# A change to a kernel

A Trainium2 kernel in raw Bass. Each change is traced through the code before it is run; then its result is given, and at the end why.

## The inputs

From the reference program:

~~~python
kernel_name = 'mk_gnn_resnorm_d1_gnn_r8_e929a3'
~~~

The reference program's inputs, by name, type and shape:

~~~text
x: float32 [12500, 64]
src: int32 [412500]
dst: int32 [412500]
edge_attr_18: float32 [412500, 18]
L0_gnn_qkv_w: float32 [64, 128]
L0_gnn_qkv_b: float32 [128]
L0_gnn_k_rpe_w: float32 [18, 32]
L0_gnn_k_rpe_b: float32 [32]
L0_gnn_q_rpe_w: float32 [18, 32]
L0_gnn_q_rpe_b: float32 [32]
L0_gnn_v_rpe_w: float32 [18, 64]
L0_gnn_v_rpe_b: float32 [64]
~~~

## The kernel

This version passes the check below. Parts that the changes do not touch are left out, as marked.

~~~python
import math
from contextlib import ExitStack
import numpy as np
import concourse.bass as bass
from concourse import mybir
F32 = mybir.dt.float32
BF16 = mybir.dt.bfloat16
I32 = mybir.dt.int32
ALU = mybir.AluOpType
ACT = mybir.ActivationFunctionType
AX = mybir.AxisListType
P = 128
N, E = 12500, 412500
DIM, H, D = 64, 4, 8
DH, VD = H * D, DIM // H
ATTR = 18
NB = math.ceil(N / P)
NN = NB * P
CT = 4
CE = CT * P
NS = 2
HALF = 2
NCH = math.ceil(E / (CE * NS * HALF)) * NS * HALF
EP = NCH * CE
NT = NCH * CT
SC = NCH // NS
TURNS = SC // HALF
KV = DH + DIM
REC = KV + H
WP = 101
WG = NCH // WP
K_ROWS = CT * ATTR + 1
BIG = 1.0e30
S0 = 56
SP = 16
SUM = 4
RB = 4
GN = 14
SX = 16
RROWS = EP + S0 + SX
XG = 7
assert WP * WG == NCH and NCH % (NS * HALF) == 0 and NB % (2 * XG) == 0 and NT % (NS * 16) == 0 and NT // 32 % 2 == 1
def row_of(v):
    return v.rearrange("(a n) -> a n", a=1)
def gnn_kernel(nc, x, xT, src_lin, src_tiles, dst_lin, dst_tiles, attr, qkv_w, qkv_b, k_rpe_w, k_rpe_b,
               q_rpe_w, q_rpe_b, v_rpe_w, v_rpe_b, out):
    lo_dram = nc.dram_tensor("lo_dram", (NCH, CE), BF16, kind="Internal").ap()
    dl_dram = nc.dram_tensor("dl_dram", (NCH, CE), BF16, kind="Internal").ap()
    win_dram = nc.dram_tensor("win_dram", (NCH,), I32, kind="Internal").ap()
    over_dram = nc.dram_tensor("over_dram", (NCH,), F32, kind="Internal").ap()
    kv_dram = nc.dram_tensor("kv_dram", (NN, KV), F32, kind="Internal").ap()
    rec_dram = nc.dram_tensor("rec_dram", (RROWS, REC), F32, kind="Internal").ap()
    with ExitStack() as keep:
        def kept(name, shape, dt=F32):
            return keep.enter_context(nc.sbuf_tensor(name, shape, dt))
        T = dict(
# ... lines 57 to 69 left out
        T["lo_f"] = digits.enter_context(nc.sbuf_tensor("lo_f", [P, NT], F32))
        T["hi_f"] = digits.enter_context(nc.sbuf_tensor("hi_f", [P, NT], F32))
# ... lines 72 to 77 left out
def tables_stage(nc, T, xT, src_lin, src_tiles, dst_lin, qkv_w, qkv_b, k_rpe_w, k_rpe_b,
# ... lines 79 to 83 left out
    PER_TURN = 32
    GROUPS = ((0, 6), (6, 10), (16, 6), (22, 10))
    NG = len(GROUPS)
    COUNT_TURNS = NT // PER_TURN
    with ExitStack() as ctx:
        def sb(name, shape, dt=F32):
            return ctx.enter_context(nc.sbuf_tensor(name, shape, dt))
        def sem(name):
            return ctx.enter_context(nc.semaphore(name))
# ... lines 93 to 116 left out
        kvt = sb("kvt", [P, NB, KV])
        tail = sb("tail", [S0 + SX, REC])
        ps_hist = ctx.enter_context(nc.psum_tensor("ps_hist", [P, NS, 256], F32))
        ps_half = ctx.enter_context(nc.psum_tensor("ps_half", [P, 512], F32))
        ps_row = ctx.enter_context(nc.psum_tensor("ps_row", [P, 512], F32))
        ps_x = [ctx.enter_context(nc.psum_tensor(f"ps_x{i}", [P, 8, P], F32)) for i in range(2)]
# ... lines 123 to 179 left out
        def _(pool):
# ... lines 181 to 192 left out
            with pool.Fori(0, COUNT_TURNS) as it:
                for i in (1, 3):
                    first, n = GROUPS[i]
                    pool.wait_ge(hi_signs, NG * it + i + 1)
                    pool.tensor_tensor(above[i // 2][:, :, :],
                                       hi_f[:, bass.ds(PER_TURN * it + first, n)].unsqueeze(2).broadcast_to((P, n, NB + 1)),
                                       cols_half[:, :].unsqueeze(1).broadcast_to((P, n, NB + 1)),
                                       ALU.subtract).then_inc(subtracted, 1)
        @block.vector
        def _(dve):
# ... lines 203 to 213 left out
            def step(ins):
                nonlocal n
                n += 1
                ins.then_inc(steps, 1)
                dve.wait_ge(steps, n)
# ... lines 219 to 238 left out
            with dve.Fori(0, COUNT_TURNS) as it:
                for i, (first, n_tiles) in enumerate(GROUPS):
                    dve.wait_ge(tallied, NG * it + i + 1)
                    dve.tensor_tensor(h_lo[i][:, :, :], iota_row[:, :].unsqueeze(1).broadcast_to((P, n_tiles, P)),
                                      lo_f[:, bass.ds(PER_TURN * it + first, n_tiles)].unsqueeze(2).broadcast_to((P, n_tiles, P)),
                                      ALU.is_equal).then_inc(lo_rows, 1)
            dve.wait_ge(win_in, 32)
# ... lines 246 to 250 left out
            step(dve.tensor_sub(base[:, :, :], signs[:, :, 0:NB], signs[:, :, 1:NB + 1]))
            step(dve.tensor_single_scalar(base[:, :, :], base[:, :, :], 0.5, ALU.mult))
            step(dve.tensor_add(deg[:, :], base[:, 0, :], base[:, 1, :]))
            step(dve.tensor_tensor_scan(incl[:, :], ones[:, :], deg[:, :], 0.0, ALU.mult, ALU.add))
            sums = dve.tensor_sub(incl[:, 0:NB - 1], incl[:, 0:NB - 1], deg[:, 0:NB - 1])
            sums.then_inc(sums_made, 1)
# ... lines 257 to 282 left out
            def tally(it, streams):
                for i, (_, n_tiles) in enumerate(GROUPS):
                    pe.wait_ge(lo_rows, NG * it + i + 1)
                    pe.wait_ge(hi_signs, NG + NG * it + i + 1)
                    for k in range(n_tiles):
                        last = nc.tensor.matmul(ps_hist[:, streams[i], 0:NB + 1], h_lo[i][:, k, :], s_hi[i][:, k, :],
                                                start=False, stop=False, skip_group_check=True)
                    last.then_inc(tallied, 1)
# ... lines 291 to 300 left out
        def _(act):
            act.sem_inc(q_read, 2)
            act.sem_inc(hi_signs, NG)
            with act.Fori(0, NB // (2 * XG)) as it:
                for i in range(2):
                    act.wait_ge(x_done, 2 + 2 * it + i + 1)
                    act.activation(kvt[:, bass.ds((2 * it + i) * XG, XG), :], ps_x[i][:, 0:XG, DH:DH + KV], ACT.Copy).then_inc(kv_made, 1)
                    act.activation(q_tab[:, bass.ds((2 * it + i) * XG, XG), :], ps_x[i][:, 0:XG, 0:DH], ACT.Copy,
                                   scale=float(D) ** -0.5).then_inc(q_read, 1)
            act.wait_ge(half_made, 1)
            act.wait_ge(digits_made, 1)
            act.activation(ps_half[:, 0:NB + 1], cols_half[:, :], ACT.Copy).then_inc(half_copied, 1)
            act.wait_ge(half_copied, 1)
            with act.Fori(0, COUNT_TURNS) as it:
# ... lines 315 to 324 left out
def sort_stage(nc, T, attr, dst_tiles, lo_dram, dl_dram, kv_dram, rec_dram):
    iota_row, iota_f, iota_p, ident, later = (T[k] for k in ("iota_row", "iota_f", "iota_p", "ident", "later"))
    lo_f, hi_f, base, w_attr, win_row, flag = (T[k] for k in ("lo_f", "hi_f", "base", "w_attr", "win_row", "flag"))
    FEATURES = (0, 2)
    UNITS = [(u, s) for u in range(HALF) for s in range(NS)]
    with ExitStack() as ctx:
        def sb(name, shape, dt=F32):
            return ctx.enter_context(nc.sbuf_tensor(name, shape, dt))
        def sem(name):
            return ctx.enter_context(nc.semaphore(name))
        NU = len(UNITS)
# ... lines 336 to 355 left out
        def pb(name, shape):
            return ctx.enter_context(nc.psum_tensor(name, shape, F32))
# ... lines 358 to 378 left out
        LOADS = {False: 16 * 4, True: 16 * 2}
        def unit_chunk(it, u, s):
            return s * SC + it * HALF + u
        def turns(eng, turn):
            with eng.Fori(0, TURNS - 1) as it:
                turn(it, False)
            turn(TURNS - 1, True)
        def load_loop(sp, general):
            if general:
                sp.dma_start(dst_i[:, :], dst_tiles).then_inc(dst_in, 16)
            with sp.Fori(0, TURNS) as it:
                for c, (u, s) in enumerate(UNITS):
# ... lines 391 to 394 left out
                    sp.dma_start(lo_b[c][:, :], spread(lo_dram, chunk)).then_inc(loaded[c], 16)
                    if not general:
                        sp.dma_start(dst_b[c][:, :], spread(dl_dram, chunk)).then_inc(loaded[c], 16)
                        w = sp.value_load(win_row[0:1, bass.ds(chunk, 1)], min_val=0, max_val=NN - P)
                        sp.dma_start(kvw[c][:, :], kv_dram[bass.ds(w, P), :]).then_inc(loaded[c], 16)
        def send_loop(pool, general):
            def turn(it, first):
                for u in range(HALF):
                    for c in range(NS * u, NS * u + NS):
# ... lines 404 to 409 left out
                    for c in range(NS * u, NS * u + NS):
# ... lines 411 to 417 left out
                        if c:
                            pool.wait_ge(scattered[c - 1], 16 * CT * it + 16 * CT)
                            pool.sem_inc(units_free, 1)
                        elif not first:
                            pool.wait_ge(scattered[NU - 1], 16 * CT * it)
                            pool.sem_inc(units_free, 1)
            pool.sem_inc(units_free, NU)
            turn(0, True)
            with pool.Fori(1, TURNS) as it:
                turn(it, False)
            pool.wait_ge(scattered[NU - 1], 16 * CT * TURNS)
        def vector_loop(dve, general):
            def columns(it, u, s):
                c = NS * u + s
                half = HALF * it + u
                dve.wait_ge(loaded[c], LOADS[general] * it + LOADS[general])
                if not (isinstance(half, int) and half == 0):
                    dve.wait_ge(counted[s], 1 + CT * (half - 1))
                dve.tensor_scalar(lo_hotT[c][:, :], lo_b[c][:, :], iota_p[:, 0:1], None, ALU.is_equal).then_inc(lo_hotT_made, 1)
# ... lines 437 to 442 left out
            def rows(it, u, s):
                c = NS * u + s
                t = unit_chunk(it, u, s) * CT
                dve.tensor_tensor(lo_hot[c][:, :, :], iota_row[:, :].unsqueeze(1).broadcast_to((P, CT, P)),
                                  lo_f[:, bass.ds(t, CT)].unsqueeze(2).broadcast_to((P, CT, P)), ALU.is_equal)
                dve.tensor_tensor(hi_hot[c][:, :, :], iota_row[:, 0:NB].unsqueeze(1).broadcast_to((P, CT, NB)),
                                  hi_f[:, bass.ds(t, CT)].unsqueeze(2).broadcast_to((P, CT, NB)),
                                  ALU.is_equal).then_inc(hots_made, 1)
            def turn(it, last):
                for u in range(HALF):
                    half = HALF * it + u
                    def pick(m):
                        dve.wait_ge(looked, CT * half + m + 1)
                        for s in range(NS):
                            c = NS * u + s
                            dve.tensor_tensor_reduce(
                                out=picked[m % 2][s][:, :], in0=hi_hot[c][:, m, :],
                                in1=ps_look[m % 2][:, P * s:P * s + NB], scale=1.0, scalar=0.0, op0=ALU.mult,
                                op1=ALU.add, accum_out=place[c][:, m:m + 1]).then_inc(placed, 1)
                    nit, nu = (it, u + 1) if u + 1 < HALF else (it + 1, 0)
                    if not (last and nu == 0):
                        columns(nit, nu, 0)
                        pick(0)
# ... lines 466 to 474 left out
                    for s in range(NS):
                        c = NS * u + s
                        dve.wait_ge(kv_copied, NU * it + c + 1)
                        dve.tensor_tensor(qk[s][:, :, :], ps_feat[s][:, :, KV:KV + DH], recs[c][:, :, 0:DH],
                                          ALU.mult).then_inc(dotted, 1)
                    for s in range(NS):
                        c = NS * u + s
# ... lines 482 to 491 left out
            for s in range(NS):
                columns(0, 0, s)
                rows(0, 0, s)
            turns(dve, turn)
        def tensor_loop(pe, general):
            def match(it, u, m):
                half = HALF * it + u
                for s in range(NS):
                    pe.wait_ge(lo_hotT_made, NS * half + s + 1)
                if m or not isinstance(half, int) or half:
                    pe.wait_ge(masked, CT * half + m)
                nc.tensor.matmul(ps_eq[m % 2][:, 0:NS * P], ident_b[:, :], not_later[:, :, :], start=True, stop=False)
                for s in range(NS):
                    eT = lo_hotT[NS * u + s][:, P * m:P * (m + 1)]
                    last = nc.tensor.matmul(ps_eq[m % 2][:, P * s:P * (s + 1)], eT, eT, start=False, stop=(s == NS - 1))
                last.then_inc(matched, 1)
            def turn(it, last_turn):
                for u in range(HALF):
                    half = HALF * it + u
                    def attributes(s):
                        c = NS * u + s
                        pe.wait_ge(loaded[c], LOADS[general] * it + LOADS[general])
                        pe.wait_ge(recs_made, NS * half + s + 1)
                        nc.tensor.matmul(ps_feat[s][:, :, :], at[c][:, :], w_attr[:, :, :], start=True, stop=False)
                    def at_dst(s):
                        c = NS * u + s
                        if general:
                            pe.wait_ge(kv_got[c], 16 * CT * it + 16 * CT)
                        else:
                            pe.wait_ge(dst_hotT_made, NU * it + c + 1)
                        for j in range(CT):
                            hotT = ident[:, :] if general else dst_hotT[c][:, P * j:P * (j + 1)]
                            kv = kvg[c][:, j, :] if general else kvw[c][:, :]
                            last = nc.tensor.matmul(ps_feat[s][:, j, 0:KV], hotT, kv, start=False, stop=(j == CT - 1))
                        last.then_inc(feats, 1)
# ... lines 527 to 537 left out
                            if s == NS - 1:
                                last.then_inc(looked, 1)
                            nc.tensor.matmul(ps_cnt[s][:, 0:NB], lo_hot[c][:, m, :], hi_hot[c][:, m, :], start=False,
                                             stop=False, skip_group_check=True).then_inc(counted[s], 1)
                    nit, nu = (it, u + 1) if u + 1 < HALF else (it + 1, 0)
                    for m in range(CT):
                        if m + 1 < CT:
                            match(it, u, m + 1)
                        elif not (last_turn and nu == 0):
                            match(nit, nu, 0)
                        look(m)
                        if m in FEATURES:
                            attributes(FEATURES.index(m))
                            at_dst(FEATURES.index(m))
            match(0, 0, 0)
            turns(pe, turn)
        def scalar_loop(act, general):
            def earlier(half, m):
                act.wait_ge(matched, CT * half + m + 1)
                act.activation(same[m % 2][:, :, :], ps_eq[m % 2][:, 0:NS * P].rearrange("p (s e) -> p s e", s=NS),
                               ACT.Relu).then_inc(masked, 1)
            def turn(it, last):
                for u in range(HALF):
                    half = HALF * it + u
                    for m in range(CT):
                        if m + 1 < CT:
                            earlier(half, m + 1)
                        elif not (last and u == HALF - 1):
                            earlier(half + 1, 0)
                        if m - 1 in FEATURES:
                            s = FEATURES.index(m - 1)
                            c = NS * u + s
                            act.wait_ge(feats, NU + NU * it + c + 1)
                            act.wait_ge(units_free, NU * it + c + 1)
                            act.activation(recs[c][:, :, 0:KV], ps_feat[s][:, :, 0:KV], ACT.Copy).then_inc(kv_copied, 1)
                        for s in range(NS):
                            act.wait_ge(counted[s], 1 + CT * half + m + 1)
                            act.activation(free_rec[s][:, :], ps_cnt[s][:, 0:NB], ACT.Copy).then_inc(next_ready[s], 1)
            earlier(0, 0)
            turns(act, turn)
        def both_ways(eng, loop):
            general = eng.value_load(flag[0:1, 0:1], min_val=0, max_val=1)
            with eng.If(general < 1):
                loop(eng, False)
            with eng.Else():
                loop(eng, True)
        block = ctx.enter_context(nc.Block())
        @block.sync
        def _(sp):
            sp.wait_ge(ones_set, NU)
            both_ways(sp, load_loop)
        @block.gpsimd
        def _(pool):
            both_ways(pool, send_loop)
        @block.vector
        def _(dve):
            for s in range(NS):
                dve.tensor_single_scalar(not_later[:, s, :], later[:, :], -1.0, ALU.add).then_inc(consts, 1)
            dve.tensor_copy(ident_b[:, :], ident[:, :]).then_inc(consts, 1)
            for c in range(NU):
                dve.memset(at[c][:, :], 1.0).then_inc(ones_set, 1)
            dve.sem_inc(placed, 2 * NS)
            dve.sem_inc(recs_made, NS)
            both_ways(dve, vector_loop)
        @block.tensor
        def _(pe):
            for s in range(NS):
                pe.sem_inc(counted[s], 1)
            pe.sem_inc(feats, NU)
            pe.wait_ge(consts, NS + 1)
            for s in range(NS):
                nc.tensor.matmul(ps_cnt[s][:, 0:NB], ident[:, :], base[:, s, :], start=True, stop=False,
                                 skip_group_check=True)
            both_ways(pe, tensor_loop)
        @block.scalar
        def _(act):
            act.sem_inc(masked, 1)
            for s in range(NS):
                act.activation(free_rec[s][:, :], base[:, s, :], ACT.Copy).then_inc(next_ready[s], 1)
            both_ways(act, scalar_loop)
def spread(table, chunk):
    return table[bass.ds(chunk, 1), :].partition_broadcast(P).rearrange("p a e -> p (a e)")
def attend_stage(nc, T, x, rec_dram, out):
    iota_f, ident, q_tab, base, deg = (T[k] for k in ("iota_f", "ident", "q_tab", "base", "deg"))
    with ExitStack() as ctx:
        def sb(name, shape, dt=F32):
            return ctx.enter_context(nc.sbuf_tensor(name, shape, dt))
        def sem(name):
            return ctx.enter_context(nc.semaphore(name))
        def pb(name, shape):
            return ctx.enter_context(nc.psum_tensor(name, shape, F32))
        more_dram = nc.dram_tensor("more_dram", (NB,), I32, kind="Internal").ap()
        start_i = sb("start_i", [P, NB], I32)
        most = sb("most", [NB, 1])
        more_i = sb("more_i", [NB, 1], I32)
        more = sb("more", [1, NB], I32)
        next_x = sb("next_x", [P, NB])
        left = sb("left", [P, NB])
        y = sb("y", [P, NB, DIM])
        spread_out = sb("spread_out", [P, 2, DIM])
        idx = [sb(f"idx{i}", [P, 1], I32) for i in range(RB)]
        rec = [sb(f"rec{i}", [P, S0, REC]) for i in range(RB)]
        neg = [sb(f"neg{i}", [P, H]) for i in range(RB)]
        den = [sb(f"den{i}", [P, H]) for i in range(RB)]
        qk = [sb(f"qk_s{i}", [P, S0, DH]) for i in range(2)]
        msg = [sb(f"msg{i}", [P, S0, DIM]) for i in range(2)]
        beyond = [sb(f"beyond{i}", [P, S0]) for i in range(2)]
        past = [sb(f"past{i}", [P, S0]) for i in range(2)]
        known = [sb(f"known{i}", [P, H, S0]) for i in range(2)]
        acc = [sb(f"acc{i}", [P, DIM]) for i in range(2)]
        idx_x = sb("idx_x", [P, 1], I32)
        rec_x = sb("rec_x", [P, SX, REC])
        qk_x = sb("qk_x", [P, SX, DH])
        lg_x = sb("lg_x", [P, H, SX])
        past_x = sb("past_x", [P, SX])
        prob_x = sb("prob_x", [P, H, SX])
        msg_x = sb("msg_x", [P, SX, DIM])
        neg_x, fall, fall_e, den_x = (sb(k, [P, H]) for k in ("neg_x", "fall", "fall_e", "den_x"))
        acc_x = sb("acc_x", [P, DIM])
        minus_mean = sb("minus_mean", [P, NB])
        rstd = sb("rstd", [P, NB])
        eps = sb("eps", [P, 1])
        ps_q = [pb(f"ps_q{i}", [P, 512]) for i in range(2)]
        ps_lg = [pb(f"ps_lg{i}", [P, H, P]) for i in range(2)]
        ps_prob = [pb(f"ps_prob{i}", [P, H, P]) for i in range(2)]
        ps_sum = [pb(f"ps_sum{i}", [P, 2 * SUM, DIM]) for i in range(2)]
        ps_deg = ps_sum[1][0:NB, 0:2, :].rearrange("p s f -> p (s f)")
        x_in, deg_up, more_made, more_out, more_in = (sem(n) for n in ("xs_in", "deg_up", "more_made", "more_out", "more_in"))
        ends, eps_set, rooted, normed, y_out = sem("ends"), sem("eps_set"), sem("rooted"), sem("normed"), sem("y_out")
        averaged, squared, centred = sem("averaged"), sem("squared"), sem("centred")
        rec_in = [sem(f"rec_in{i}") for i in range(RB)]
        start_made, idx_made, q_up, qk_made, dotted_all, past_made, known_made, with_known, topped, expd, dve_spent, summed = (
            sem(n) for n in ("start_made", "idx_made", "q_up", "qk_made", "dotted_all", "past_made", "known_made", "with_known",
                             "topped", "expd", "dve_spent", "summed"))
        whole, den_safe, den_inv, scaled, added, beyond_made = (
            sem(n) for n in ("whole", "den_safe", "den_inv", "scaled", "added", "beyond_made"))
        xi_made, xr_in, x_maxed, x_expd, x_steps = (sem(n) for n in ("xi_made", "xr_in", "x_maxed", "x_expd", "x_steps"))
        gathers, masks = sem("gathers"), sem("masks")
        MORE = 16
        def steps(eng, step):
            for b in range(2):
                step(b, b, 0)
            with eng.Fori(0, (NB - 2 - RB) // RB) as it:
                for j in range(RB):
                    step(RB * it + 2 + j, 2 + j, it)
            for b in range(NB - RB, NB):
                step(b, b % RB, b // RB)
        def is_last(b, n):
            return isinstance(b, int) and b >= NB - n
        def is_first(b, n):
            return isinstance(b, int) and b < n
        def by_head(t):
            return t.rearrange("p (h d) -> p h d", h=H)
        def further(eng, b, passes, one):
            m = eng.value_load(more[0:1, bass.ds(b, 1)], min_val=0, max_val=EP)
            with eng.If(m > 0):
                with eng.Fori(0, m):
                    one(eng.snap(passes))
                    eng.reg_add(passes, passes, 1)
        def count(eng, name):
            passes = eng.alloc_register(name)
            eng.reg_mov(passes, 0)
            return passes
        block = ctx.enter_context(nc.Block())
        @block.sync
        def _(sp):
            sp.dma_start(y[:, :, :], x.rearrange("(b p) f -> p b f", p=P)).then_inc(x_in, 16)
            sp.wait_ge(more_made, 1)
            sp.dma_start(more_dram.rearrange("(b a) -> b a", a=1), more_i[:, :]).then_inc(more_out, 16)
            sp.wait_ge(more_out, 16)
            sp.dma_start(more[:, :], row_of(more_dram)).then_inc(more_in, 16)
            full = N // P
            for g in range(NB // GN):
                sp.wait_ge(normed, g + 1)
                b0, b1 = g * GN, min((g + 1) * GN, full)
                sp.dma_start(out[b0 * P:b1 * P, :].rearrange("(b p) f -> p b f", p=P), y[:, b0:b1, :]).then_inc(y_out, 16)
            sp.dma_start(out[full * P:N, :], y[0:N - full * P, full, :]).then_inc(y_out, 16)
            sp.wait_ge(y_out, 16 * (NB // GN + 1))
        @block.gpsimd
        def _(pool):
            def gather(r, b):
                pool.tensor_copy(idx[r][:, :], start_i[:, bass.ds(b, 1)]).then_inc(idx_made, 1)
                pool.wait_ge(idx_made, b + 1)
                pool.sem_inc(gathers, 1)
                pool.indirect_dma_start(rec[r][:, :, :].rearrange("p s f -> p (s f)"), None, rec_dram[:, :],
                                        bass.IndirectOffsetOnAxis(idx[r][:, 0:1], 0)).then_inc(rec_in[r], 16)
            def edge_part(r, b, turn):
                i = r % 2
                if not is_first(b, 2):
                    pool.wait_ge(with_known, b - 1)
                pool.tensor_tensor(beyond[i][:, :], iota_f[:, 0:S0], deg[:, bass.ds(b, 1)].broadcast_to((P, S0)),
                                   ALU.subtract).then_inc(beyond_made, 1)
                pool.wait_ge(beyond_made, b + 1)
                pool.sem_inc(masks, 1)
                pool.tensor_scalar(past[i][:, :], beyond[i][:, :], 0.0, -BIG, ALU.is_ge, ALU.mult).then_inc(past_made, 1)
                pool.wait_ge(rec_in[r], 16 * turn + 16)
                pool.wait_ge(past_made, b + 1)
                pool.tensor_tensor(known[i][:, :, :].rearrange("p h s -> p s h"), rec[r][:, :, KV:REC],
                                   past[i][:, :].unsqueeze(2).broadcast_to((P, S0, H)), ALU.add).then_inc(known_made, 1)
            def add_on(b, j):
                r, i = j % RB, j % 2
                row = y[:, bass.ds(b, 1), :].rearrange("p a f -> p (a f)")
                pool.wait_ge(whole, b + 1)
                pool.wait_ge(den_inv, b + 1)
                pool.tensor_tensor(by_head(acc[i][:, :]), by_head(acc[i][:, :]),
                                   den[r][:, :].unsqueeze(2).broadcast_to((P, H, VD)), ALU.mult).then_inc(scaled, 1)
                pool.wait_ge(scaled, b + 1)
                pool.tensor_tensor(row, acc[i][:, :], row, ALU.add).then_inc(added, 1)
            def step(b, j, turn):
                r = j % RB
                if not is_first(b, 2):
                    further(pool, b - 2, passes, gather_more)
                    add_on(b - 2, j - 2)
                if not is_last(b, 2):
                    edge_part((j + 2) % RB, b + 2, turn + (j + 2) // RB)
                if not is_last(b, RB):
                    pool.wait_ge(dve_spent, b + 1)
                    gather(r, b + RB)
            def gather_more(done):
                pool.wait_ge(xi_made, done + 1)
                pool.sem_inc(gathers, 1)
                pool.indirect_dma_start(rec_x[:, :, :].rearrange("p s f -> p (s f)"), None, rec_dram[:, :],
                                        bass.IndirectOffsetOnAxis(idx_x[:, 0:1], 0)).then_inc(xr_in, 16)
            pool.sem_inc(added, 2)
            pool.wait_ge(start_made, 1)
            for b in range(RB):
                gather(b, b)
            edge_part(0, 0, 0)
            edge_part(1, 1, 0)
            pool.wait_ge(x_in, 16)
            pool.wait_ge(more_in, 16)
            passes = count(pool, "pool_passes")
            steps(pool, step)
            for b in range(NB - 2, NB):
                further(pool, b, passes, gather_more)
                add_on(b, b)
        @block.tensor
        def _(pe):
            nc.tensor.transpose(ps_deg, deg[:, :], ident[:, :]).then_inc(deg_up, 1)
            def step(b, j, turn):
                i = j % 2
                pe.wait_ge(dve_spent, b + 1)
                for k in range(0, S0, SUM):
                    last = nc.tensor.matmul(ps_sum[i][:, 0:SUM, :], ident[:, :], msg[i][:, k:k + SUM, :], start=(k == 0),
                                            stop=(k + SUM == S0))
                last.then_inc(summed, 1)
            steps(pe, step)
        @block.vector
        def _(dve):
            n = 0
            def end(ins):
                nonlocal n
                n += 1
                ins.then_inc(ends, 1)
                dve.wait_ge(ends, n)
            dve.memset(eps[:, :], 1e-5).then_inc(eps_set, 1)
            dve.tensor_copy(start_i[:, :], base[:, 0, :]).then_inc(start_made, 1)
            for i in range(2):
                end(dve.memset(ps_lg[i][:, :, S0:S0 + 1], -BIG / 2))
            dve.wait_ge(deg_up, 1)
            end(dve.reduce_max(most[:, :], ps_deg, AX.X))
            end(dve.tensor_scalar(most[:, :], most[:, :], float(SX - 1 - S0), 0.0, ALU.add, ALU.max))
            end(dve.tensor_copy(more_i[:, :], most[:, :]))
            dve.tensor_single_scalar(more_i[:, :], more_i[:, :], int(math.log2(SX)), ALU.arith_shift_right).then_inc(more_made, 1)
            end(dve.tensor_single_scalar(left[:, :], deg[:, :], -float(S0), ALU.add))
            end(dve.tensor_scalar(next_x[:, :], base[:, 0, :], float(S0), float(EP), ALU.add, ALU.min))
            dve.wait_ge(x_in, 16)
            def logit_ops(b, j, turn):
                r, i = j % RB, j % 2
                lg = ps_lg[i][:, :, 0:S0]
                def dot():
                    dve.wait_ge(rec_in[r], 16 * turn + 16)
                    dve.wait_ge(q_up, b + 1)
                    dve.tensor_tensor(qk[i][:, :, :], rec[r][:, :, 0:DH], ps_q[i][:, 0:DH].unsqueeze(1).broadcast_to((P, S0, DH)),
                                      ALU.mult).then_inc(qk_made, 1)
                def total():
                    dve.wait_ge(qk_made, b + 1)
                    dve.tensor_reduce(lg.rearrange("p h s -> p s h"), qk[i][:, :, :].rearrange("p s (h d) -> p s h d", h=H), AX.X,
                                      ALU.add).then_inc(dotted_all, 1)
                def edge():
                    dve.wait_ge(dotted_all, b + 1)
                    dve.wait_ge(known_made, b + 1)
                    dve.tensor_tensor(lg, lg, known[i][:, :, :], ALU.add).then_inc(with_known, 1)
                def top():
                    dve.wait_ge(with_known, b + 1)
                    dve.tensor_reduce(neg[r][:, :], ps_lg[i][:, :, 0:S0 + 1], AX.X, ALU.max, negate=True).then_inc(topped, 1)
                return dot, total, edge, top
            def sum_ops(b, j):
                r, i = j % RB, j % 2
                def gather_sums():
                    dve.wait_ge(summed, b + 1)
                    dve.wait_ge(added, b + 1)
                    dve.tensor_reduce(acc[i][:, :], ps_sum[i][:, 0:SUM, :].rearrange("p s f -> p f s"), AX.X,
                                      ALU.add).then_inc(whole, 1)
                def more_and_safe():
                    further(dve, b, passes, lambda done: one_more(b, r, i, done))
                    dve.tensor_single_scalar(den[r][:, :], den[r][:, :], 1e-16, ALU.add).then_inc(den_safe, 1)
                def invert():
                    dve.wait_ge(den_safe, b + 1)
                    dve.reciprocal(den[r][:, :], den[r][:, :]).then_inc(den_inv, 1)
                return gather_sums, more_and_safe, invert
            def one_more(b, r, i, done):
                kx = 0
                def chain(ins):
                    nonlocal kx
                    kx += 1
                    ins.then_inc(x_steps, 1)
                    dve.wait_ge(x_steps, MORE * done + kx)
                at_b = bass.ds(b, 1)
                by_slot = lg_x[:, :, :].rearrange("p h s -> p s h")
                dve.wait_ge(whole, b + 1)
                dve.tensor_copy(idx_x[:, :], next_x[:, at_b]).then_inc(xi_made, 1)
                chain(dve.tensor_scalar(past_x[:, :], iota_f[:, 0:SX], left[:, at_b], -BIG, ALU.is_ge, ALU.mult))
                chain(dve.tensor_scalar(next_x[:, at_b], next_x[:, at_b], float(SX), float(EP), ALU.add, ALU.min))
                chain(dve.tensor_single_scalar(left[:, at_b], left[:, at_b], -float(SX), ALU.add))
                dve.wait_ge(xr_in, 16 * done + 16)
                chain(dve.tensor_tensor(qk_x[:, :, :], rec_x[:, :, 0:DH], q_tab[:, at_b, :].broadcast_to((P, SX, DH)), ALU.mult))
                chain(dve.tensor_reduce(by_slot, qk_x[:, :, :].rearrange("p s (h d) -> p s h d", h=H), AX.X, ALU.add))
                chain(dve.tensor_tensor(by_slot, by_slot, rec_x[:, :, KV:REC], ALU.add))
                chain(dve.tensor_tensor(lg_x[:, :, :], lg_x[:, :, :], past_x[:, :].unsqueeze(1).broadcast_to((P, H, SX)), ALU.add))
                chain(dve.tensor_reduce(neg_x[:, :], lg_x[:, :, :], AX.X, ALU.max, negate=True))
                chain(dve.tensor_tensor(neg_x[:, :], neg_x[:, :], neg[r][:, :], ALU.min))
                dve.tensor_tensor(fall[:, :], neg_x[:, :], neg[r][:, :], ALU.subtract).then_inc(x_maxed, 1)
                dve.wait_ge(x_maxed, done + 1)
                chain(dve.tensor_copy(neg[r][:, :], neg_x[:, :]))
                dve.wait_ge(x_expd, done + 1)
                chain(dve.tensor_tensor(den[r][:, :], den[r][:, :], fall_e[:, :], ALU.mult))
                chain(dve.tensor_tensor(den[r][:, :], den[r][:, :], den_x[:, :], ALU.add))
                chain(dve.tensor_tensor(by_head(acc[i][:, :]), by_head(acc[i][:, :]),
                                        fall_e[:, :].unsqueeze(2).broadcast_to((P, H, VD)), ALU.mult))
                chain(products_of_values(dve, rec_x, prob_x[:, :, :], msg_x, 0, SX))
                chain(dve.tensor_reduce(acc_x[:, :], msg_x[:, :, :].rearrange("p s f -> p f s"), AX.X, ALU.add))
                chain(dve.tensor_tensor(acc[i][:, :], acc[i][:, :], acc_x[:, :], ALU.add))
                assert kx == MORE, kx
            def step(b, j, turn):
                r, i = j % RB, j % 2
                nothing = lambda: None
                dot, total, edge, top = (nothing,) * 4 if is_last(b, 1) else logit_ops(b + 1, j + 1, turn + (j + 1) // RB)
                gather_sums, more_and_safe, invert = (nothing,) * 3 if is_first(b, 2) else sum_ops(b - 2, j - 2)
                gather_sums()
                dot()
                more_and_safe()
                dve.wait_ge(expd, b + 1)
                products_of_values(dve, rec[r], ps_prob[i][:, :, 0:S0], msg[i], 0, S0 // 2)
                total()
                invert()
                products_of_values(dve, rec[r], ps_prob[i][:, :, 0:S0], msg[i], S0 // 2, S0).then_inc(dve_spent, 1)
                edge()
                top()
            dve.wait_ge(more_in, 16)
            passes = count(dve, "dve_passes")
            for op in logit_ops(0, 0, 0):
                op()
            steps(dve, step)
            for b in range(NB - 2, NB):
                for op in sum_ops(b, b):
                    op()
            dve.wait_ge(added, NB + 2)
            dve.wait_ge(squared, NB)
            for g in range(NB // GN):
                rows = y[:, g * GN:(g + 1) * GN, :]
                dve.tensor_tensor(rows, rows, minus_mean[:, g * GN:(g + 1) * GN].unsqueeze(2).broadcast_to((P, GN, DIM)),
                                  ALU.add).then_inc(centred, 1)
            dve.wait_ge(rooted, 1)
            end(dve.reciprocal(rstd[:, :], rstd[:, :]))
            for g in range(NB // GN):
                rows = y[:, g * GN:(g + 1) * GN, :]
                dve.wait_ge(centred, g + 1)
                dve.tensor_tensor(rows, rows, rstd[:, g * GN:(g + 1) * GN].unsqueeze(2).broadcast_to((P, GN, DIM)),
                                  ALU.mult).then_inc(normed, 1)
        @block.scalar
        def _(act):
            def query(b, j):
                if not is_first(b, 2):
                    act.wait_ge(qk_made, b - 1)
                act.activation(ps_q[j % 2][:, 0:DH], q_tab[:, bass.ds(b, 1), :].rearrange("p a f -> p (a f)"), ACT.Copy).then_inc(q_up, 1)
            def exps(p, logits, negated, total, done):
                for h in range(H):
                    last = act.activation(p[:, h, :], logits[:, h, :], ACT.Exp, bias=negated[:, h:h + 1],
                                          accum_out=total[:, h:h + 1])
                last.then_inc(done, 1)
            def softmax(b, j):
                act.wait_ge(topped, b + 1)
                exps(ps_prob[j % 2][:, :, 0:S0], ps_lg[j % 2][:, :, 0:S0], neg[j % RB], den[j % RB], expd)
            def one_more(done):
                act.wait_ge(x_maxed, done + 1)
                act.activation(fall_e[:, :], fall[:, :], ACT.Exp)
                exps(prob_x, lg_x, neg_x, den_x, x_expd)
            def step(b, j, turn):
                if not is_last(b, 2):
                    query(b + 2, j + 2)
                if not is_first(b, 2):
                    further(act, b - 2, passes, one_more)
                if not is_last(b, 1):
                    softmax(b + 1, j + 1)
                if not is_first(b, 2):
                    statistics(b - 2)
            def statistics(b):
                row = y[:, bass.ds(b, 1), :].rearrange("p a f -> p (a f)")
                act.wait_ge(added, b + 3)
                act.activation(spread_out[:, 0, :], row, ACT.Copy, scale=-1.0 / DIM,
                               accum_out=minus_mean[:, bass.ds(b, 1)]).then_inc(averaged, 1)
                act.wait_ge(averaged, b + 1)
                act.activation(spread_out[:, 1, :], row, ACT.Square, bias=minus_mean[:, bass.ds(b, 1)],
                               accum_out=rstd[:, bass.ds(b, 1)]).then_inc(squared, 1)
            query(0, 0)
            query(1, 1)
            act.wait_ge(more_in, 16)
            passes = count(act, "act_passes")
            softmax(0, 0)
            steps(act, step)
            for b in range(NB - 2, NB):
                further(act, b, passes, one_more)
                statistics(b)
            act.wait_ge(eps_set, 1)
            act.wait_ge(squared, NB)
            act.activation(rstd[:, :], rstd[:, :], ACT.Sqrt, bias=eps[:, 0:1], scale=1.0 / DIM).then_inc(rooted, 1)
def products_of_values(eng, rec, prob, msg, s0, s1):
    return eng.tensor_tensor(
        msg[:, s0:s1, :].rearrange("p s (h d) -> p s h d", h=H),
        rec[:, s0:s1, DH:KV].rearrange("p s (h d) -> p s h d", h=H),
        prob[:, :, s0:s1].rearrange("p h s -> p s h").unsqueeze(3).broadcast_to((P, s1 - s0, H, VD)), ALU.mult)
def kernel(x, src, dst, edge_attr_18, L0_gnn_qkv_w, L0_gnn_qkv_b, L0_gnn_k_rpe_w, L0_gnn_k_rpe_b,
           L0_gnn_q_rpe_w, L0_gnn_q_rpe_b, L0_gnn_v_rpe_w, L0_gnn_v_rpe_b):
    import concourse.bacc as bacc
    from concourse.bass_utils import run_bass_kernel_spmd
    x, src, dst, attr = (np.asarray(a) for a in (x, src, dst, edge_attr_18))
    pad = (N + np.arange(EP - E) % (NN - N)).astype(np.int32)
    src = np.concatenate([src, pad])
    dst = np.concatenate([dst, pad])
    attr = np.concatenate([attr, np.zeros((EP - E, ATTR), attr.dtype)])
    x = np.concatenate([x, np.zeros((NN - N, DIM), x.dtype)])
    arrays = {
        "x": x,
        "xT": np.ascontiguousarray(x.T),
        "src_lin": src,
        "src_tiles": np.ascontiguousarray(src.reshape(NT, P).T),
        "dst_lin": dst,
        "dst_tiles": np.ascontiguousarray(dst.reshape(NT, P).T),
        "attr": np.ascontiguousarray(attr.reshape(NCH, CT, P, ATTR).transpose(0, 1, 3, 2)).reshape(NCH, CT * ATTR, P),
        "qkv_w": L0_gnn_qkv_w, "qkv_b": L0_gnn_qkv_b, "k_rpe_w": L0_gnn_k_rpe_w, "k_rpe_b": L0_gnn_k_rpe_b,
        "q_rpe_w": L0_gnn_q_rpe_w, "q_rpe_b": L0_gnn_q_rpe_b, "v_rpe_w": L0_gnn_v_rpe_w, "v_rpe_b": L0_gnn_v_rpe_b,
    }
    nc = bacc.Bacc("TRN2", target_bir_lowering=False, num_devices=1)
    feed, args = {}, []
    for name, a in arrays.items():
        a = np.ascontiguousarray(a)
        feed[f"in_{name}"] = a
        args.append(nc.dram_tensor(f"in_{name}", a.shape, mybir.dt.from_np(a.dtype), kind="ExternalInput").ap())
    args.append(nc.dram_tensor("out_y", (N, DIM), F32, kind="ExternalOutput").ap())
    gnn_kernel(nc, *args)
    r = run_bass_kernel_spmd(nc, [feed], core_ids=[0])
    return r.results[0]["out_y"]
~~~

## The check

Each version is built for the chip and then run in the instruction-level simulator with its race detector on. The run must end, and the outputs must be finite and agree with the reference within bounds. A version can fail by a data race, a semaphore race, a deadlock, NaN or inf, wrong values, a read of memory that it has not written, or a refusal by the build. The simulator fills memory that was never written with NaN and refuses most reads of bytes that still belong to an earlier tile. The race detector takes semaphore waits and drains, with what follows from them, as order. Queue order serves between TensorE's matmuls and transposes, except in the row-tile case below; on another engine it does not order a compute instruction's write after an earlier compute instruction's read, whatever the distance. It also counts as data races, when nothing orders them, two engines on one PSUM bank and 32-partition quadrant, reads included; two matmuls from different row tiles of one tiling mode into one bank and quadrant; and two Pool instructions in which different Q7 cores both read or both write the same 16 partitions, the cores being counted from each operand's start partition. A wait on an engine's compute instruction covers its earlier compute instructions. Most reads of SBUF or PSUM bytes last written under another tensor's name are refused, padding included.

## Change 1, to the kernel above

~~~diff
--- before.py
+++ after.py
@@ -644,6 +644,7 @@
         beyond = [sb(f"beyond{i}", [P, S0]) for i in range(2)]
         past = [sb(f"past{i}", [P, S0]) for i in range(2)]
         known = [sb(f"known{i}", [P, H, S0]) for i in range(2)]
+        prob_s = [sb(f"prob_s{i}", [P, H, SP]) for i in range(2)]
         acc = [sb(f"acc{i}", [P, DIM]) for i in range(2)]
         idx_x = sb("idx_x", [P, 1], I32)
         rec_x = sb("rec_x", [P, SX, REC])
@@ -671,9 +672,11 @@
                              "topped", "expd", "dve_spent", "summed"))
         whole, den_safe, den_inv, scaled, added, beyond_made = (
             sem(n) for n in ("whole", "den_safe", "den_inv", "scaled", "added", "beyond_made"))
+        prob_copied, pool_spent = sem("prob_copied"), sem("pool_spent")
         xi_made, xr_in, x_maxed, x_expd, x_steps = (sem(n) for n in ("xi_made", "xr_in", "x_maxed", "x_expd", "x_steps"))
         gathers, masks = sem("gathers"), sem("masks")
         MORE = 16
+        SH = (S0 - SP) // 2
         def steps(eng, step):
             for b in range(2):
                 step(b, b, 0)
@@ -744,14 +747,19 @@
                 pool.wait_ge(scaled, b + 1)
                 pool.tensor_tensor(row, acc[i][:, :], row, ALU.add).then_inc(added, 1)
             def step(b, j, turn):
-                r = j % RB
+                r, i = j % RB, j % 2
+                pool.wait_ge(prob_copied, b + 1)
+                if not is_first(b, 2):
+                    pool.wait_ge(summed, b - 1)
+                products_of_values(pool, rec[r], prob_s[i][:, :, :], msg[i], S0 - SP, S0).then_inc(pool_spent, 1)
+                if not is_last(b, 2):
+                    edge_part((j + 2) % RB, b + 2, turn + (j + 2) // RB)
                 if not is_first(b, 2):
                     further(pool, b - 2, passes, gather_more)
                     add_on(b - 2, j - 2)
-                if not is_last(b, 2):
-                    edge_part((j + 2) % RB, b + 2, turn + (j + 2) // RB)
                 if not is_last(b, RB):
                     pool.wait_ge(dve_spent, b + 1)
+                    pool.wait_ge(pool_spent, b + 1)
                     gather(r, b + RB)
             def gather_more(done):
                 pool.wait_ge(xi_made, done + 1)
@@ -777,6 +785,7 @@
             def step(b, j, turn):
                 i = j % 2
                 pe.wait_ge(dve_spent, b + 1)
+                pe.wait_ge(pool_spent, b + 1)
                 for k in range(0, S0, SUM):
                     last = nc.tensor.matmul(ps_sum[i][:, 0:SUM, :], ident[:, :], msg[i][:, k:k + SUM, :], start=(k == 0),
                                             stop=(k + SUM == S0))
@@ -878,10 +887,10 @@
                 dot()
                 more_and_safe()
                 dve.wait_ge(expd, b + 1)
-                products_of_values(dve, rec[r], ps_prob[i][:, :, 0:S0], msg[i], 0, S0 // 2)
+                products_of_values(dve, rec[r], ps_prob[i][:, :, 0:SH], msg[i], 0, SH)
                 total()
                 invert()
-                products_of_values(dve, rec[r], ps_prob[i][:, :, 0:S0], msg[i], S0 // 2, S0).then_inc(dve_spent, 1)
+                products_of_values(dve, rec[r], ps_prob[i][:, :, SH:2 * SH], msg[i], SH, 2 * SH).then_inc(dve_spent, 1)
                 edge()
                 top()
             dve.wait_ge(more_in, 16)
@@ -919,6 +928,10 @@
             def softmax(b, j):
                 act.wait_ge(topped, b + 1)
                 exps(ps_prob[j % 2][:, :, 0:S0], ps_lg[j % 2][:, :, 0:S0], neg[j % RB], den[j % RB], expd)
+                act.wait_ge(expd, b + 1)
+                if not is_first(b, 2):
+                    act.wait_ge(pool_spent, b - 1)
+                act.activation(prob_s[j % 2][:, :, :], ps_prob[j % 2][:, :, S0 - SP:S0], ACT.Copy).then_inc(prob_copied, 1)
             def one_more(done):
                 act.wait_ge(x_maxed, done + 1)
                 act.activation(fall_e[:, :], fall[:, :], ACT.Exp)
@@ -956,7 +969,7 @@
     return eng.tensor_tensor(
         msg[:, s0:s1, :].rearrange("p s (h d) -> p s h d", h=H),
         rec[:, s0:s1, DH:KV].rearrange("p s (h d) -> p s h d", h=H),
-        prob[:, :, s0:s1].rearrange("p h s -> p s h").unsqueeze(3).broadcast_to((P, s1 - s0, H, VD)), ALU.mult)
+        prob.rearrange("p h s -> p s h").unsqueeze(3).broadcast_to((P, s1 - s0, H, VD)), ALU.mult)
 def kernel(x, src, dst, edge_attr_18, L0_gnn_qkv_w, L0_gnn_qkv_b, L0_gnn_k_rpe_w, L0_gnn_k_rpe_b,
            L0_gnn_q_rpe_w, L0_gnn_q_rpe_b, L0_gnn_v_rpe_w, L0_gnn_v_rpe_b):
     import concourse.bacc as bacc
~~~

### Trace

1. The diff, hunk by hunk.
   - New SBUF `prob_s[0..1]`, [P, 4, 16] F32, 256 B each.
   - New semaphores `prob_copied` and `pool_spent`; `SH = (56-16)//2 = 20`.
   - Pool `step`: waits on `prob_copied` and `summed`, then a Pool product over slots 40..56 of `msg[i]`. `edge_part` moves ahead of `further`/`add_on`. A `pool_spent` wait comes before `gather`.
   - PE `step`: an extra wait on `pool_spent`.
   - DVE `step`: products over 0..20 and 20..40, reading `ps_prob[i]`.
   - ACT `softmax`: waits on `expd` and `pool_spent`, then a copy from `ps_prob[j%2]` slots 40..56 to `prob_s[j%2]`, incrementing `prob_copied`.
   - `products_of_values`: `prob` is no longer sliced inside.

2. Shapes. The ranges 0..20, 20..40 and 40..56 cover all 56 slots once. The DVE passes `ps_prob[i][:, :, 0:SH]` (20 slots) and `[:, :, SH:2 * SH]` (20). Pool passes 16 slots of `prob_s`. `one_more` passes `prob_x[:, :, :]` with `0, SX`, 16 against 16. Every call matches `s1 - s0`. The space growth is 512 B and the total cannot be formed, because part of `T` is left out.

3. Legality on Pool. The product reads `rec[r]` and `prob_s[i]` and writes `msg[i]`, all SBUF. The Trainium skill bars GpSimd from PSUM, and the copy exists for that reason. All operands start at partition 0, so each Q7 core stays on its own 16 partitions.

4. First write of `prob_s`. Pool trip b=0 does `pool.wait_ge(prob_copied, b + 1)`, value 1, which `softmax(0)` supplies after writing all of `prob_s[0]`. Trip 1 waits for 2, from `softmax(1)` in ACT `step(0)`. No read comes before its write.

5. Can ACT overwrite `prob_s` too soon? `softmax(2)` waits for `pool_spent` 1, the product of trip 0, before writing `prob_s[0]`. At b=50 it waits for 49, the product of trip 48. The buffer parity agrees.

6. `msg[i]`. Pool at b=2 waits for `summed` 1, PE's sums of trip 0, the previous reader of `msg[0]`. The DVE has the same order through `gather_sums`, `summed >= b - 1`. PE waits for both `dve_spent` and `pool_spent` at b+1, so it sees all 56 slots.

7. `rec[r]`. Pool reads it at trip b after its own earlier `edge_part` waited on `rec_in[r]`. The refill `gather(r, b + RB)` follows both `dve_spent` and `pool_spent` at b+1. Closed.

8. Does the moved `edge_part` stall or race? At trip b it handles b+2 and waits for `with_known` b+1, which the DVE gives in `edge()` of its trip b-1. That `edge()` needs `known_made` b+1, from Pool trip b-2. `rec_in` for b+2 comes from a gather at trip b-2. The readers of `known[i]` and `past[i]` are behind that wait, and `beyond[i]` was read before `past_made`, which Pool had waited on.

9. Is there a waiting cycle? ACT `step(b)` runs `softmax(b+1)`, needing `pool_spent` b from Pool trip b-1, which needs `prob_copied` b from `softmax(b-1)`, two calls earlier. Pool's `add_on(b-2)` needs `den_inv` and `whole` b-1 from DVE trip b. DVE trip b needs `expd` b+1 from ACT step b-1, `summed` b-1 from PE trip b-2 and, for reusing `acc`, `added` b-1 from an earlier Pool trip. In an extra pass, ACT `further` comes before `softmax(b+1)`, and Pool's `gather_more` needs only `xi_made`. At b=97 Pool waits for `prob_copied` 98, from `softmax(97)` in ACT step 96. No cycle appears.

10. `ps_prob` rewritten by ACT after its own copy. Queue order on ACT does not order a write after an earlier read. `softmax(2)` waits for `topped` 3. `top()` for 2 follows `edge()`, which waits for `known_made` 3, and Pool makes that in `edge_part` at trip 0, after `wait_ge(prob_copied, 1)`. The copy of 0 is therefore complete before `ps_prob[0]` is rewritten. The moved `edge_part` changes nothing here, since it still follows the wait. Closed.

11. The copy beside the DVE's reads. `ps_prob[i]` is [P, 4, 128] F32, 2048 B per partition, exactly one bank. Softmax for b does:
   `exps(...)` with `last.then_inc(done, 1)` on `expd`; `act.wait_ge(expd, b + 1)`; `act.activation(prob_s[...], ps_prob[j % 2][:, :, S0 - SP:S0], ACT.Copy).then_inc(prob_copied, 1)`.
   The DVE does `dve.wait_ge(expd, b + 1)` and then reads `ps_prob[i][:, :, 0:SH]`. Both are released by the same increment and read the same bank in all four quadrants. Is one ordered before the other?

12. Search for an order, b=0. Before its first product the DVE has waited for `rec_in[1]` 16, `q_up` 2 and `expd` 1. `q_up` 2 comes from `query(1, 1)`, issued before `softmax(0)`. `expd` 1 comes from the last Exp, before the copy. The DVE never waits on `prob_copied`. In the other direction, ACT waits for `expd` 1 only, with no `dve_spent` wait before the copy. Neither side orders the other.

13. A middle trip, b=50. The DVE waits for `summed` 49, `added` 49, `q_up` 52 and `expd` 51. `added` 49 is `add_on(46)` in Pool trip 48, behind `prob_copied` 49, which covers only the copy of 48. `q_up` 52 is `query(51)`, issued in ACT step 49 before `softmax(50)`. Only an extra pass for block 48, with its `x_expd` wait, would put the copy of 50 first. Blocks with `more` zero lack it, and b=0 and b=1 never have it.

14. Do disjoint slots (40..56 against 0..20) help? No. The Trainium skill says ScalarE read with VectorE read on one bank and quadrant raises `PSUM_COLLISION` even at disjoint columns, and the check counts it as a race. The DVE's second product, 20..40, is equally uncovered.

15. Weighing. Shapes, slot reuse, `msg`, `rec` and the waits close. The unordered pair is met in the first softmax of the attend stage: ACT's copy from `ps_prob[0]` against the DVE's first product from the same bank. Both start from `expd` 1, so they are likely to overlap in time as well as lacking order. No other fault ranks before it. The forecast is a data race in the form of a PSUM bank conflict.

Verdict before the run: it fails with a data race (chance of passing: 4 in 100).

### Result

The version failed with a data race.

~~~text
PsumBankConflict: PSUM bank conflict (core 0): Activation READ(ps_prob0) and the earlier DVE READ(ps_prob0) both use PSUM bank 4, partitions 0-31, and nothing orders them: the earlier instruction is DVE instruction #12590 and engine Activation is only synchronized with DVE instructions through #12588.
Prior Instruction I-4132 : DVE TensorTensor wait:S[expd]>=1 out=[dt.float32@msg0_set:[[3584, 128], [1, 1280]]] in=[dt.float32@rec0_set+32:[[5600, 128], [100, 20], [1, 64]], dt.float32@ps_prob0_set:[[512, 128], [1, 20], [128, 4], [0, 16]]] op=AluOpType.mult 
Current Instruction I-5405 : ACT Activation wait:S[expd]>=1 out=[dt.float32@prob_s0_set:[[64, 128], [1, 64]]] in=[dt.float32@ps_prob0_set+40:[[512, 128], [128, 4], [1, 16]], 0, 1, 0] func=ActivationFunctionType.Copy  update:S[prob_copied]++1
~~~

## Trying a fix

Steps 11 and 12 found this fault: ACT's copy of `ps_prob0` from offset 40 and DVE instruction #12590, both behind `expd` 1, read bank 4 unordered; Activation has DVE covered only through #12588. The DVE needs `prob_copied` before its first product.

~~~diff
--- before.py
+++ after.py
@@ -888,4 +888,5 @@
                 more_and_safe()
                 dve.wait_ge(expd, b + 1)
+                dve.wait_ge(prob_copied, b + 1)
                 products_of_values(dve, rec[r], ps_prob[i][:, :, 0:SH], msg[i], 0, SH)
                 total()
~~~

Both DVE products of block b now follow ACT's copy, and the next Exp into that bank already follows them through `topped`. The new risk is a waiting cycle: the copy needs `pool_spent` b-1 from Pool trip b-2, whose waits lead back only to earlier DVE trips. Moving `edge_part` before `add_on` loosened the reuse of `den`, but `statistics` waits for `added` first. No second fault is seen, so a pass is likely. Chance of passing: 92 in 100.

The patched version passed the check.

The run confirms that the patched version is free of the conflict and of a waiting cycle in the checked run; it was not run on a chip. The patch cures the fault. It gives up the overlap of ACT's copy with the DVE's first product. The old `expd` wait is redundant beside it.

## Why change 1 failed

The deciding rule, that two engines must not use one bank and quadrant at once, reads included, is in the check and in the Trainium skill's PSUM page. That page measured colliding reads mostly returning wrong data, so a chip would be harmed when the two overlap.

Before the change, ACT's next access to that tensor after its Exps was the rewrite two blocks later, behind `topped`, which the DVE raises after its products of the earlier block.

The trace in hindsight. The forecast was right, by the right cause. Steps 11 and 12 decided it, and both hold. The message confirms the pair, the shared bank and block 0. The patched version settles the doubts of steps 2 to 10 for the checked run: coverage of the slots, `prob_s` reuse, `msg`, `rec`, the moved `edge_part` and the feared waiting cycle. Step 14's second product, 20 to 40, is not named by the message, but the added wait precedes it too. Only the space total of step 2 rested on a left-out line, and the build accepted it.

To carry over. When a change adds a second engine's read of a PSUM tensor, check that it is ordered against the first engine's reads of the same bank and quadrant, even at disjoint columns; two waits on the same semaphore value give no order between the two readers.
